# A change to a kernel

A Trainium2 kernel in Tile for eight cores. Each change is traced through the code before it is run; then its result is given, and at the end why.

## The inputs

From the reference program:

~~~python
kernel_name = 'mk_seq_postln_d1_jaxref_r4_7d7797'
~~~

The reference program's inputs, by name, type and shape, before any split over the cores:

~~~text
L0_attn_x: bfloat16 [4, 1024, 256]
L0_attn_w_qkv: bfloat16 [768, 256]
L0_attn_b_qkv: bfloat16 [768]
L0_attn_w_out: bfloat16 [256, 256]
L0_attn_b_out: bfloat16 [256]
L0_ffn_router_w: bfloat16 [256, 64]
L0_ffn_router_b: bfloat16 [64]
L0_ffn_w1: bfloat16 [64, 256, 64]
L0_ffn_b1: bfloat16 [64, 64]
L0_ffn_w2: bfloat16 [64, 64, 256]
L0_ffn_b2: bfloat16 [64, 256]
L0_ffn_sw1: bfloat16 [2, 256, 512]
L0_ffn_sb1: bfloat16 [2, 512]
L0_ffn_sw2: bfloat16 [2, 512, 256]
L0_ffn_sb2: bfloat16 [2, 256]
~~~

## The kernel

This version passes the check below.

~~~python
import concourse.bass as bass
from concourse import mybir
F32 = mybir.dt.float32
BF16 = mybir.dt.bfloat16
F16 = mybir.dt.float16
AF = mybir.ActivationFunctionType
ALU = mybir.AluOpType
AX = mybir.AxisListType.X
ENG = mybir.EngineType
P = 128
def input_shard_spec():
    return {"L0_attn_x": (("core_a", "core_b"), None, None)}
def kernel(tc, ins, outs):
    nc = tc.nc
    out = outs[0]
    x = ins["L0_attn_x"][:, :, :].rearrange("o s d -> (o s) d")
    with (
        tc.sbuf_pool(name="const", bufs=1) as cp,
        tc.sbuf_pool(name="work", bufs=3) as wp,
        tc.psum_pool(name="pss", bufs=3) as pss,
        tc.psum_pool(name="pso", bufs=2) as pso,
        tc.manual_schedule(engines={ENG.Activation, ENG.PE, ENG.SP, ENG.Pool}),
    ):
        ident = cp.tile([P, P], BF16, name="ident")
        warm = cp.tile([P, 512], BF16, name="warm")
        nc.vector.memset(warm[:], 0.0)
        nc.vector.memset(ident[:], 1.0)
        nc.gpsimd.affine_select(
            out=ident[:], in_=ident[:], compare_op=ALU.is_equal, fill=0.0, base=0, pattern=[[-1, P]], channel_multiplier=1
        )
        brqk = cp.tile([36, 4, 32], BF16, name="brqk")
        nc.vector.memset(brqk[:], 0.0)
        nc.vector.memset(brqk[0:4, :, 16:17], 1.0)
        wTp = cp.tile([P, 2, 2, 16, 32], BF16, name="wTp")
        nc.vector.memset(wTp[:, :, :, :, 16:32], 0.0)
        hv = nc.vector.partition_id() % 2
        idf = cp.tile([P, P], F16, name="idf")
        ngp = cp.tile([P, 4, 4, 4, 32], F16, name="ngp")
        va = cp.tile([P, 8, 16, 17], F16, name="va")
        mhalf = cp.tile([P, 2], F32, name="mhalf")
        xse = cp.tile([P, 2, 8, 17], F32, name="xse")
        cwT = cp.tile([66, 512], BF16, name="cwT")
        xs = cp.tile([P, 8, 256], BF16, name="xs")
        xres0 = cp.tile([P, 256], BF16, name="xres0")
        xa = x.rearrange("(a r) d -> r a d", a=2)
        wqkv = cp.tile([P, 6, 256], BF16, name="wqkv")
        wo = cp.tile([P, 2, 256], BF16, name="wo")
        brow = cp.tile([40, P], BF16, name="brow")
        bvc = cp.tile([P, 2, 1], BF16, name="bvc")
        bo_bc = cp.tile([P, 256], BF16, name="bo_bc")
        rw = cp.tile([P, 2, 64], BF16, name="rw")
        rb_bc = cp.tile([P, 64], BF16, name="rb_bc")
        w1s = cp.tile([P, 2, 64, 64], BF16, name="w1s")
        w2s = cp.tile([P, 32, 256], BF16, name="w2s")
        sw1s = cp.tile([P, 2, 2, 512], BF16, name="sw1s")
        sw2s = cp.tile([P, 2, 4, 256], BF16, name="sw2s")
        b2s = cp.tile([66, 256], BF16, name="b2s")
        scr = cp.tile([P, 1], BF16, name="scr")
        bqkv = ins["L0_attn_b_qkv"]
        nc.scalar.activation(scr[:], warm[:, 0:1], AF.Exp)
        nc.scalar.dma_start(out=wqkv[:], in_=ins["L0_attn_w_qkv"][:, :].rearrange("(t p) d -> p t d", p=P))
        nc.sync.dma_start(out=xs[:, 0:2, :], in_=xa[0:P, :, :])
        h = nc.sync.partition_id() % 2
        nc.sync.dma_start(
            out=xs[:, 2:5, :], in_=x[bass.ds(128 + h * 512, 384), :].rearrange("(t p) d -> p t d", p=P)
        )
        nc.sync.dma_start(
            out=xs[:, 5:8, :], in_=x[bass.ds(640 - h * 512, 384), :].rearrange("(t p) d -> p t d", p=P)
        )
        nc.gpsimd.dma_start(out=brqk[0:4, :, 0:16], in_=bqkv[256:512].rearrange("(u j d) -> u j d", j=4, d=16))
        nc.gpsimd.dma_start(out=brqk[32:36, :, 0:16], in_=bqkv[0:256].rearrange("(u j d) -> u j d", j=4, d=16))
        nc.gpsimd.tensor_copy(idf[:], ident[:])
        nc.gpsimd.memset(ngp[:].rearrange("p u t j c -> p (u t j c)"), 0.0)
        nc.gpsimd.memset(va[:, :, :, 16:17], 1.0)
        nc.gpsimd.memset(mhalf[:], -0.5)
        nc.gpsimd.memset(xse[64:128, :, :, :], 0.0)
        nc.gpsimd.memset(cwT[64:66, :], 1.0)
        nc.sync.dma_start(out=wo[:], in_=ins["L0_attn_w_out"][:, :].rearrange("(t p) d -> p t d", p=P))
        nc.sync.dma_start(out=bvc[:], in_=bqkv[512:768].rearrange("(k p o) -> p k o", p=P, o=1))
        nc.sync.dma_start(out=bo_bc[:], in_=ins["L0_attn_b_out"][:].partition_broadcast(P))
        for a in range(2):
            nc.sync.dma_start(out=xres0[a * 64 : a * 64 + 64, :], in_=xa[bass.ds(h * 64, 64), a, :])
        nc.sync.dma_start(out=rw[:], in_=ins["L0_ffn_router_w"][:, :].rearrange("(p k) e -> p k e", k=2))
        nc.sync.dma_start(out=rb_bc[:], in_=ins["L0_ffn_router_b"][:].partition_broadcast(P))
        nc.sync.dma_start(out=brow[0:32, :], in_=ins["L0_ffn_b1"][:, :].rearrange("(m e) h -> m (e h)", e=2))
        nc.sync.dma_start(out=brow[32:40, :], in_=ins["L0_ffn_sb1"][:, :].rearrange("s (c p) -> (s c) p", p=P))
        nc.sync.dma_start(out=sw1s[:], in_=ins["L0_ffn_sw1"][:, :, :].rearrange("s (p k) h -> p s k h", k=2))
        nc.sync.dma_start(out=sw2s[:], in_=ins["L0_ffn_sw2"][:, :, :].rearrange("s (c p) d -> p s c d", p=P))
        nc.sync.dma_start(out=b2s[0:64, :], in_=ins["L0_ffn_b2"][:, :])
        nc.sync.dma_start(out=b2s[64:66, :], in_=ins["L0_ffn_sb2"][:, :])
        w1v = ins["L0_ffn_w1"][:, :, :].rearrange("e (p k) h -> p k e h", k=2)
        w2v = ins["L0_ffn_w2"][:, :, :].rearrange("e h d -> (e h) d").rearrange("(m p) d -> p m d", p=P)
        for i in range(4):
            for k in range(2):
                nc.sync.dma_start(out=w1s[:, k, i * 16 : i * 16 + 16, :], in_=w1v[:, k, i * 16 : i * 16 + 16, :])
            nc.sync.dma_start(out=w2s[:, i * 8 : i * 8 + 8, :], in_=w2v[:, i * 8 : i * 8 + 8, :])
        wTv = cp.tile([P, 2, 256], BF16, name="wTv")
        woT = cp.tile([P, 2, 256], BF16, name="woT")
        xT = cp.tile([P, 2, 1024], BF16, name="xT")
        xTo = cp.tile([P, 2, P], BF16, name="xTo")
        bcol = cp.tile([P, 40], F32, name="bcol")
        bqk = cp.tile([P, 8], F32, name="bqk")
        pw = pso.tile([P, 512], F32, name="pw", tag="o")
        for i in range(7):
            nc.tensor.matmul(pw[:], lhsT=warm[:, 0:P], rhs=warm[:], start=True, stop=True)
        pt = pss.tile([P, 2, 1024], BF16, name="pt", tag="s")
        for k in range(2):
            for t in range(6):
                nc.tensor.transpose(pt[:, k, t * P : t * P + P], wqkv[:, t, k * P : k * P + P], ident[:])
        def w_copy(cp_, k):
            cp_(
                wTp[:, k, :, :, 0:16].rearrange("p s a d -> p (s a) d"),
                pt[:, k, 0:512].rearrange("p (a d) -> p a d", d=16),
            )
        def x_transposes(c):
            px = pss.tile([P, 2, 1024], BF16, name="px", tag="s")
            for k in range(2):
                for t in range(4):
                    nc.tensor.transpose(
                        px[:, k, t * P : t * P + P], xs[:, c * 4 + t, k * P : k * P + P], ident[:]
                    )
            nc.scalar.copy(xT[:, 0, c * 512 : c * 512 + 512], px[:, 0, 0:512])
            nc.vector.tensor_copy(xT[:, 1, c * 512 : c * 512 + 512], px[:, 1, 0:512])
        w_copy(nc.scalar.copy, 0)
        w_copy(nc.vector.tensor_copy, 1)
        x_transposes(0)
        x_transposes(1)
        nc.vector.tensor_copy(
            xTo[:].rearrange("p k (a s r) -> p k a s r", a=2, s=1),
            xT[:, :, 0:256].rearrange("p k (a s r) -> p k a s r", a=2, s=2)[:, :, :, bass.ds(hv, 1), :],
        )
        pb_ = pso.tile([P, 1024], BF16, name="pb_", tag="o")
        nc.tensor.transpose(pb_[:, 0:36], brqk[:].rearrange("r j c -> r (j c)"), ident[0:36, 0:36])
        nc.vector.tensor_copy(bqk[:, 4:8], pb_[:, 0:4])
        nc.vector.tensor_scalar(bqk[:, 0:4], pb_[:, 32:36], 0.25, None, ALU.mult)
        qa = cp.tile([P, 4, 512], F16, name="qa")
        qb = cp.tile([P, 4, 512], F16, name="qb")
        kT = cp.tile([P, 4, 1024], F16, name="kT")
        kT8 = kT[:].rearrange("p u (t k) -> p u t k", k=P)
        def q_proj(u):
            pq = pso.tile([P, 512], F32, name="pq", tag="o")
            for k in range(2):
                lq = wTp[:, k, 0, 4 * u : 4 * u + 4, :].rearrange("p a d -> p (a d)")
                nc.tensor.matmul(
                    pq[:, 0:P], lhsT=lq, rhs=xTo[:, k, :], start=(k == 0), stop=False, skip_group_check=True
                )
                nc.tensor.matmul(
                    pq[:, P:512], lhsT=lq, rhs=xT[:, k, 256:640], start=False, stop=(k == 1), skip_group_check=True
                )
            if u < 2:
                nc.vector.tensor_scalar(qa[:, u, :], pq[:], 0.25, bqk[:, u : u + 1], ALU.mult, ALU.add)
            else:
                nc.scalar.activation(qa[:, u, :], pq[:], AF.Identity, bias=bqk[:, u : u + 1], scale=0.25)
        def k_proj(u):
            pk = pss.tile([P, 2, 512], F32, name="pk", tag="s")
            for c in range(2):
                for k in range(2):
                    nc.tensor.matmul(
                        pk[:, c, :],
                        lhsT=wTp[:, k, 1, 4 * u : 4 * u + 4, :].rearrange("p a d -> p (a d)"),
                        rhs=xT[:, k, c * 512 : c * 512 + 512],
                        start=(k == 0),
                        stop=(k == 1),
                    )
            kb = bqk[:, 4 + u : 5 + u]
            if u < 2:
                nc.scalar.activation(kT[:, u, 0:512], pk[:, 0, :], AF.Identity, bias=kb)
                nc.vector.tensor_scalar(kT[:, u, 512:1024], pk[:, 1, :], kb, None, ALU.add)
            else:
                nc.scalar.activation(kT[:, u, :], pk[:].rearrange("p c q -> p (c q)"), AF.Identity, bias=kb)
        def v_proj(c):
            pv = pss.tile([P, 4, 256], F32, name="pv", tag="s")
            for i in range(4):
                for k in range(2):
                    nc.tensor.matmul(
                        pv[:, i, :],
                        lhsT=xT[:, k, (4 * c + i) * P : (4 * c + i) * P + P],
                        rhs=wTv[:, k, :],
                        start=(k == 0),
                        stop=(k == 1),
                    )
            nc.scalar.copy(
                va[:, 4 * c : 4 * c + 4, :, :].rearrange("p t a d -> p (t a) d")[:, :, 0:16],
                pv[:].rearrange("p t (a d) -> p (t a) d", d=16),
            )
        bvr = cp.tile([P, 2, P], BF16, name="bvr")
        nc.gpsimd.tensor_copy(bvr[:], bvc[:].to_broadcast([P, 2, P]))
        bo2 = cp.tile([P, 256], F32, name="bo2")
        xr = cp.tile([P, 4, 256], F32, name="xr")
        def side_consts():
            po = pso.tile([P, 1024], BF16, name="po", tag="o")
            for t in range(2):
                for k in range(2):
                    nc.tensor.transpose(
                        po[:, k * 256 + t * P : k * 256 + t * P + P], wo[:, t, k * P : k * P + P], ident[:]
                    )
            nc.tensor.transpose(po[:, 512:552], brow[:], ident[0:40, 0:40])
            nc.scalar.copy(woT[:].rearrange("p k d -> p (k d)"), po[:, 0:512])
            nc.scalar.copy(bcol[:], po[:, 512:552])
        def side_consts2():
            pbv = pso.tile([P, 512], F32, name="pbv", tag="o")
            for k in range(2):
                nc.tensor.matmul(pbv[:, 0:256], lhsT=bvr[:, k, :], rhs=woT[:, k, :], start=(k == 0), stop=(k == 1))
            nc.vector.tensor_tensor(bo2[:], pbv[:, 0:256], bo_bc[:], ALU.add)
            nc.gpsimd.tensor_tensor(xr[:, 0, :], xres0[:], bo2[:], ALU.add)
            for t in range(1, 4):
                nc.gpsimd.tensor_tensor(xr[:, t, :], xs[:, t + 1, :], bo2[:], ALU.add)
        mB = cp.tile([P, 2, 4, 2], F32, name="mB")
        mC = cp.tile([64, 2, 2, 4], F32, name="mC")
        ob = cp.tile([P, 4, 256], F16, name="ob")
        def max_steps(c, g):
            steps = []
            def far(jj, part):
                ka = 256 + 384 * part
                ps = pss.tile([P, 2, 512], F32, name="psx", tag="s")
                for ui in range(2):
                    for j2 in range(2):
                        r = (2 * jj + j2) * 32
                        nc.tensor.matmul(
                            ps[ui * 64 : ui * 64 + 64, j2, 0:384],
                            lhsT=qa[r : r + 32, 2 * g + ui, 0:64],
                            rhs=kT[r : r + 32, 2 * g + ui, ka : ka + 384],
                            start=True,
                            stop=True,
                            tile_position=(r, ui * 64),
                        )
                nc.vector.tensor_reduce(
                    mB[:, g, 2 * jj : 2 * jj + 2, part], ps[:, :, 0:384], AX, ALU.max, negate=True
                )
            def far_end():
                nc.vector.tensor_tensor(mB[:, g, :, 0], mB[:, g, :, 0], mB[:, g, :, 1], ALU.min)
                for ui in range(2):
                    nc.vector.tensor_copy(mC[:, g, ui, :], mB[ui * 64 : ui * 64 + 64, g, :, 0])
            def near(u, jj):
                ps = pss.tile([P, 2, 2, 256], F32, name="ps1", tag="s")
                for t2 in range(2):
                    t = 2 * c + t2
                    for j2 in range(2):
                        r = (2 * jj + j2) * 32
                        nc.tensor.matmul(
                            ps[:, j2, t2, :].rearrange("p (a k) -> p a k", a=2),
                            lhsT=qa[r : r + 32, u, t * P : t * P + P],
                            rhs=kT8[r : r + 32, u, 0 : t + 2 : t + 1, :],
                            start=True,
                            stop=True,
                        )
                nc.vector.tensor_reduce(
                    ngp[:, u, 2 * c : 2 * c + 2, 2 * jj : 2 * jj + 2, 16].rearrange("p t j -> p j t"),
                    ps[:],
                    AX,
                    ALU.max,
                    negate=True,
                )
            if c == 0:
                for jj in range(2):
                    for part in range(2):
                        steps.append(lambda jj=jj, part=part: far(jj, part))
            for ui in range(2):
                for jj in range(2):
                    def st(u=2 * g + ui, jj=jj, first=(ui == 0 and jj == 0)):
                        near(u, jj)
                        if first and c == 0:
                            far_end()
                    steps.append(st)
            return steps
        def max_insert(c, g):
            if c == 0:
                nc.vector.tensor_tensor(
                    ngp[0:64, 2 * g : 2 * g + 2, 0, :, 16],
                    ngp[0:64, 2 * g : 2 * g + 2, 0, :, 16],
                    mC[:, g, :, :],
                    ALU.min,
                )
            pg = pss.tile([P, 2, 256], F32, name="pg", tag="s")
            for ui in range(2):
                u = 2 * g + ui
                nc.tensor.matmul(
                    pg[:, ui, :],
                    lhsT=idf[:],
                    rhs=qa[:, u, c * 256 : c * 256 + 256],
                    start=(ui == 0),
                    stop=False,
                    skip_group_check=True,
                )
            for ui in range(2):
                u = 2 * g + ui
                for t2 in range(2):
                    nc.tensor.matmul(
                        pg[:, ui, t2 * P : t2 * P + P],
                        lhsT=ngp[:, u, 2 * c + t2, :, :].rearrange("p j c -> p (j c)"),
                        rhs=idf[:],
                        start=False,
                        stop=True,
                        skip_group_check=True,
                    )
            nc.scalar.copy(qb[:, 2 * g : 2 * g + 2, c * 256 : c * 256 + 256], pg[:])
        def scores(pieces):
            w = sum(q1 - q0 for _, _, _, q0, q1 in pieces[0])
            ps = pss.tile([P, 2, 512], F32, name="ps2", tag="s")
            off = 0
            for i in range(len(pieces[0])):
                for j2 in range(2):
                    j, u, kt, q0, q1 = pieces[j2][i]
                    nc.tensor.matmul(
                        ps[:, j2, off : off + q1 - q0],
                        lhsT=kT[j * 32 : j * 32 + 32, u, kt * P : kt * P + P],
                        rhs=qb[j * 32 : j * 32 + 32, u, q0:q1],
                        start=True,
                        stop=True,
                    )
                off += q1 - q0
            pT = wp.tile([P, 2, 512], F16, name="pT", bufs=6)
            nc.scalar.activation(pT[:, :, 0:w], ps[:, :, 0:w], AF.Exp)
            return pT
        def attend_steps(c, g):
            st = {}
            own = [(2 * c + t2 + 1, (2 * c + t2) * P) for t2 in range(2)]
            def views():
                if "pos" not in st:
                    pos = pso.tile([P, 512], F32, name="pos", tag="o")
                    st["pos"] = pos
                    st["pov"] = pos[:, 0:272].rearrange("p (t a d) -> p t a d", t=2, a=8)
                    st["pox"] = pos[:, 272:408].rearrange("p (j d) -> p j d", j=4)
                return st["pov"], st["pox"]
            def near_s(u, jj):
                st[u, jj] = scores(
                    [
                        [(j, u, 0, c * 256, c * 256 + 256)] + [(j, u, kt, q0, q0 + P) for kt, q0 in own]
                        for j in (2 * jj, 2 * jj + 1)
                    ]
                )
            def near_v(u, jj):
                first = "pos" not in st
                pov, _ = views()
                pA = st[u, jj]
                for j2 in range(2):
                    j = 2 * jj + j2
                    for t2 in range(2):
                        for i, kt in enumerate((0, own[t2][0])):
                            nc.tensor.matmul(
                                pov[:, t2, (u % 2) * 4 + j, :],
                                lhsT=pA[:, j2, i * 256 + t2 * P : i * 256 + t2 * P + P],
                                rhs=va[:, kt, 4 * u + j, :],
                                start=first,
                                stop=False,
                                skip_group_check=True,
                            )
                            first = False
            def far_s(jj, kts):
                st["x", jj, kts] = scores(
                    [
                        [(j, 2 * g + ui, kt, 0, 64) for kt in kts for ui in range(2)]
                        for j in (2 * jj, 2 * jj + 1)
                    ]
                )
            def far_v(jj, kts):
                _, pox = views()
                pX = st["x", jj, kts]
                for j2 in range(2):
                    j = 2 * jj + j2
                    for i, kt in enumerate(kts):
                        nc.tensor.matmul(
                            pox[:, j, :].rearrange("p (a d) -> p a d", a=2),
                            lhsT=pX[:, j2, i * P : i * P + P],
                            rhs=va[:, kt, 8 * g : 8 * g + 8, :].rearrange("p (a j) d -> p j a d", a=2)[:, j, :, :],
                            start=False,
                            stop=False,
                            skip_group_check=True,
                        )
            def close():
                pov, pox = views()
                rd = wp.tile([P, 2, 8], F32, name="rd")
                obv = ob[:, 2 * c : 2 * c + 2, g * P : g * P + P].rearrange("p t (a d) -> p t a d", d=16)
                if c == 0:
                    for ui in range(2):
                        nc.vector.tensor_copy(
                            xse[0:64, g, ui * 4 : ui * 4 + 4, :],
                            pox[ui * 64 : ui * 64 + 64, :, ui * 17 : ui * 17 + 17],
                        )
                    s0 = wp.tile([P, 8, 17], F32, name="s0")
                    nc.vector.tensor_tensor(s0[:], pov[:, 0, :, :], xse[:, g, :, :], ALU.add)
                    srcs = [s0[:], pov[:, 1, :, :]]
                    for t2 in range(2):
                        nc.vector.reciprocal(rd[:, t2, :], srcs[t2][:, :, 16])
                        nc.vector.tensor_tensor(
                            obv[:, t2, :, :],
                            srcs[t2][:, :, 0:16],
                            rd[:, t2, :].unsqueeze(2).to_broadcast([P, 8, 16]),
                            ALU.mult,
                        )
                else:
                    nc.vector.reciprocal(rd[:], pov[:, :, :, 16])
                    nc.vector.tensor_tensor(
                        obv, pov[:, :, :, 0:16], rd[:].unsqueeze(3).to_broadcast([P, 2, 8, 16]), ALU.mult
                    )
            pairs = []
            for ui in range(2):
                for jj in range(2):
                    u = 2 * g + ui
                    pairs.append((lambda u=u, jj=jj: near_s(u, jj), lambda u=u, jj=jj: near_v(u, jj)))
            if c == 0:
                for jj in range(2):
                    for kts in ((2, 3, 4, 5), (6, 7)):
                        pairs.append(
                            (lambda jj=jj, kts=kts: far_s(jj, kts), lambda jj=jj, kts=kts: far_v(jj, kts))
                        )
            return pairs, close
        def attend(c, g, fill, per=1):
            pairs, close = attend_steps(c, g)
            fill = list(fill)
            prev = None
            for s, v in pairs:
                s()
                for _ in range(per):
                    if fill:
                        fill.pop(0)()
                if prev:
                    prev()
                prev = v
            for f in fill[:1]:
                f()
            prev()
            close()
            for f in fill[1:]:
                f()
        oT = cp.tile([P, 2, 512], F16, name="oT")
        x1 = cp.tile([P, 4, 256], F16, name="x1")
        x1T = cp.tile([P, 2, 512], F16, name="x1T")
        mine0 = cp.tile([P, 2, 256], BF16, name="mine0")
        every0 = cp.tile([P, 8, 2, 256], BF16, name="every0")
        mine1 = [cp.tile([P, 256], BF16, name=f"mine1{t2}") for t2 in range(2)]
        every1 = [cp.tile([P, 8, 256], BF16, name=f"every1{t2}") for t2 in range(2)]
        cwd = [nc.dram_tensor(f"cwd{c}", [64, 256], BF16) for c in range(2)]
        cwb = [cp.tile([P, 32, 256], BF16, name=f"cwb{c}") for c in range(2)]
        def layernorm(dst, y):
            n = y.shape[1]
            st = wp.tile([P, n, 6], F32, name=f"st{n}")
            mv = wp.tile([P, n, 2], F32, name=f"mv{n}")
            for i in range(n):
                nc.vector.bn_stats(st[:, i, :], y[:, i, :])
            for i in range(n):
                nc.vector.bn_aggr(mv[:, i, :], st[:, i, :])
            ve = wp.tile([P, n], F32, name=f"ve{n}")
            nc.gpsimd.tensor_scalar(ve[:], mv[:, :, 1], 1e-5, None, ALU.add)
            rs = wp.tile([P, n], F32, name=f"rs{n}")
            nc.gpsimd.tensor_tensor(rs[:], ve[:], mhalf[:, 0:n], ALU.pow)
            for i in range(n):
                nc.vector.tensor_scalar(
                    dst[:, i, :], y[:, i, :], mv[:, i, 0:1], rs[:, i : i + 1], ALU.subtract, ALU.mult
                )
        def post_steps(c):
            ts = (2 * c, 2 * c + 1)
            sl = slice(c * 256, c * 256 + 256)
            st = {}
            def p1():
                pto = pss.tile([P, 2, 2, P], F16, name="pto", tag="s")
                for t in ts:
                    for k in range(2):
                        nc.tensor.transpose(pto[:, k, t % 2, :], ob[:, t, k * P : k * P + P], idf[:])
                nc.vector.tensor_copy(oT[:, :, sl], pto[:].rearrange("p k t q -> p k (t q)"))
            def p2():
                pa = pss.tile([P, 2, 256], F32, name="pa", tag="s")
                for t in ts:
                    for k in range(2):
                        nc.tensor.matmul(
                            pa[:, t % 2, :],
                            lhsT=oT[:, k, t * P : t * P + P],
                            rhs=woT[:, k, :],
                            start=(k == 0),
                            stop=(k == 1),
                        )
                y = wp.tile([P, 2, 256], F32, name="y")
                nc.vector.tensor_tensor(y[:], pa[:], xr[:, 2 * c : 2 * c + 2, :], ALU.add)
                layernorm(x1[:, 2 * c : 2 * c + 2, :], y[:])
            def p3():
                ptx = pss.tile([P, 2, 2, P], F16, name="ptx", tag="s")
                for t in ts:
                    for k in range(2):
                        nc.tensor.transpose(
                            ptx[:, k, t % 2, :], x1[:, t, :].rearrange("p (c k) -> p k c", k=2)[:, k, :], idf[:]
                        )
                nc.vector.tensor_copy(x1T[:, :, sl], ptx[:].rearrange("p k t q -> p k (t q)"))
            def r1():
                pl = pss.tile([P, 2, 64], F32, name="pl", tag="s")
                for t2 in range(2):
                    t = 2 * c + t2
                    for k in range(2):
                        nc.tensor.matmul(
                            pl[:, t2, :],
                            lhsT=x1T[:, k, t * P : t * P + P],
                            rhs=rw[:, k, :],
                            start=(k == 0),
                            stop=(k == 1),
                        )
                lg = wp.tile([P, 2, 64], F32, name="lg")
                nc.vector.tensor_tensor(lg[:], pl[:], rb_bc[:].unsqueeze(1).to_broadcast([P, 2, 64]), ALU.add)
                m8 = wp.tile([P, 2, 8], F32, name="m8")
                for t2 in range(2):
                    nc.vector.max(m8[:, t2, :], lg[:, t2, :])
                dl = wp.tile([P, 2, 64], F32, name="dl")
                nc.vector.tensor_tensor(dl[:], lg[:], m8[:, :, 0:1].to_broadcast([P, 2, 64]), ALU.subtract)
                z = wp.tile([P, 2, 64], F32, name="z")
                for t2 in range(2):
                    nc.vector.match_replace(z[:, t2, :], m8[:, t2, :], lg[:, t2, :], -3.0e38)
                sel = wp.tile([P, 2, 64], F32, name="sel")
                nc.vector.tensor_tensor(sel[:], z[:], lg[:], ALU.not_equal)
                st["dl"], st["sel"] = dl, sel
            def r2():
                sel = st["sel"]
                th = wp.tile([P, 2, 64], F32, name="th")
                nc.scalar.activation(th[:], st["dl"][:], AF.Tanh, scale=0.5)
                de = wp.tile([P, 2, 64], F32, name="de")
                nc.vector.tensor_scalar(de[:], th[:], -1.0, 1.0, ALU.mult, ALU.add)
                nc.vector.reciprocal(de[:], de[:])
                em = wp.tile([P, 2, 64], F32, name="em")
                nc.vector.scalar_tensor_tensor(em[:], th[:], 1.0, sel[:], ALU.add, ALU.mult)
                sm = wp.tile([P, 2], F32, name="sm")
                for t2 in range(2):
                    nc.vector.scalar_tensor_tensor(
                        em[:, t2, :], em[:, t2, :], 1.0, de[:, t2, :], ALU.mult, ALU.mult, accum_out=sm[:, t2 : t2 + 1]
                    )
                rc = wp.tile([P, 2], F32, name="rc")
                nc.vector.reciprocal(rc[:], sm[:])
                cw = wp.tile([P, 2, 64], BF16, name="cw")
                for t2 in range(2):
                    nc.vector.tensor_scalar(cw[:, t2, :], em[:, t2, :], rc[:, t2 : t2 + 1], None, ALU.mult)
                st["cw"] = cw
            def r3():
                pc = pss.tile([P, 2, P], BF16, name="pc", tag="s")
                for t2 in range(2):
                    nc.tensor.transpose(pc[0:64, t2, :], st["cw"][:, t2, :], ident[:])
                nc.vector.tensor_copy(
                    cwT[0:64, c * 256 : c * 256 + 256], pc[0:64, :, :].rearrange("p t q -> p (t q)")
                )
                nc.sync.dma_start(out=cwd[c][:, :], in_=cwT[0:64, c * 256 : c * 256 + 256])
                cv = cwd[c][:, :].rearrange("(m e) t -> e m t", e=2)
                for m0, m1 in ((0, 4), (4, 16), (16, 32)):
                    for e in range(2):
                        nc.sync.dma_start(
                            out=cwb[c][e * 64 : e * 64 + 64, m0:m1, :], in_=cv[e, m0:m1, :].partition_broadcast(64)
                        )
            return [p1, p2, p3, r1, r2, r3]
        def ffn_steps(c):
            sl = slice(c * 256, c * 256 + 256)
            st = {}
            def one(grp):
                shared = grp < 2
                ph = pss.tile([P, 4, 256], F32, name="ph", tag="s")
                for i in range(4):
                    mi = 4 * (grp - 2) + i
                    for k in range(2):
                        if shared:
                            lhsT = sw1s[:, grp, k, i * P : i * P + P]
                        else:
                            lhsT = w1s[:, k, 2 * mi : 2 * mi + 2, :].rearrange("p e h -> p (e h)")
                        nc.tensor.matmul(ph[:, i, :], lhsT=lhsT, rhs=x1T[:, k, sl], start=(k == 0), stop=(k == 1))
                hs = wp.tile([P, 4, 256], BF16, name="hs")
                for i in range(4):
                    bi = 32 + 4 * grp + i if shared else 4 * (grp - 2) + i
                    nc.scalar.activation(hs[:, i, :], ph[:, i, :], AF.Silu, bias=bcol[:, bi : bi + 1])
                if not shared:
                    hw = wp.tile([P, 4, 256], BF16, name="hw")
                    m0 = 4 * (grp - 2)
                    nc.vector.tensor_tensor(hw[:], hs[:], cwb[c][:, m0 : m0 + 4, :], ALU.mult)
                    hs = hw
                st[grp] = hs
            def two(grp, tiles=(0, 1)):
                if grp == 0:
                    if c == 0:
                        acc = pso.tile([P, 2, 256], F32, name="acc", tag="o")
                        st["acc"] = [acc[:, 0, :], acc[:, 1, :]]
                        st["all"] = acc
                    else:
                        st["acc"] = [pso.tile([P, 256], F32, name=f"acc{t2}", tag="o")[:] for t2 in range(2)]
                acc = st["acc"]
                for t2 in tiles:
                    for i in range(4):
                        w2 = sw2s[:, grp, i, :] if grp < 2 else w2s[:, 4 * (grp - 2) + i, :]
                        nc.tensor.matmul(
                            acc[t2],
                            lhsT=st[grp][:, i, t2 * P : t2 * P + P],
                            rhs=w2,
                            start=(grp == 0 and i == 0 and (t2 == 0 or c == 1)),
                            stop=(grp == 9 and i == 3),
                            skip_group_check=True,
                        )
                    if grp == 2:
                        t = 2 * c + t2
                        nc.tensor.matmul(
                            acc[t2],
                            lhsT=cwT[:, t * P : t * P + P],
                            rhs=b2s[:],
                            start=False,
                            stop=False,
                            skip_group_check=True,
                        )
                    if grp == 1 and c == 1:
                        nc.tensor.matmul(
                            acc[t2], lhsT=idf[:], rhs=x1[:, 2 + t2, :], start=False, stop=False, skip_group_check=True
                        )
            def close(t2=None):
                if c == 0:
                    z2 = wp.tile([P, 2, 256], F32, name="y")
                    nc.vector.tensor_tensor(z2[:], st["all"][:], x1[:, 0:2, :], ALU.add)
                    layernorm(mine0[:], z2[:])
                else:
                    layernorm(mine1[t2][:].unsqueeze(1), st["acc"][t2].unsqueeze(1))
            return [lambda i=i: one(i) for i in range(10)], two, close
        of = out[:, :, :].rearrange("b s d -> (b s) d")
        o4 = of.rearrange("(r t p) d -> p r t d", r=8, t=4)
        o64 = of.rearrange("(b s q p) d -> s p b q d", b=4, s=2, q=8)
        k_proj(0)
        k_proj(1)
        q_proj(0)
        q_proj(1)
        nc.scalar.copy(wTv[:, 0, :], pt[:, 0, 512:768])
        nc.scalar.copy(wTv[:, 1, :], pt[:, 1, 512:768])
        mA0 = max_steps(0, 0)
        extra = [
            lambda: q_proj(2),
            lambda: k_proj(2),
            lambda: q_proj(3),
            lambda: k_proj(3),
            lambda: v_proj(0),
            lambda: v_proj(1),
            side_consts,
            side_consts2,
        ]
        mA0.pop(0)()
        for m, e in zip(mA0, extra):
            m()
            e()
        mA1 = max_steps(0, 1)
        mB0 = max_steps(1, 0)
        mB1 = max_steps(1, 1)
        mA1[0]()
        extra[7]()
        max_insert(0, 0)
        mA1[1]()
        attend(0, 0, mA1[2:] + mB0[0:1] + [lambda: max_insert(0, 1)])
        attend(0, 1, mB0[1:] + mB1[0:1] + [lambda: max_insert(1, 0)] + mB1[1:])
        pA = post_steps(0)
        pB = post_steps(1)
        attend(1, 0, [lambda: max_insert(1, 1), pA[0], pA[1]])
        attend(1, 1, [pA[2], pA[3], pA[4]])
        with tc.collective(
            replica_groups=[list(range(8))], shared_outs=[every0[:], every1[0][:], every1[1][:]], sems=3
        ) as cc:
            recv = cc.sems
            oneA, twoA, closeA = ffn_steps(0)
            oneB, twoB, closeB = ffn_steps(1)
            one = oneA + oneB
            two = [lambda i=i: twoA(i) for i in range(10)] + [lambda i=i: twoB(i) for i in range(7)]
            one[0]()
            pA[5]()
            one[1]()
            side = {2: pB[0], 3: pB[1], 5: pB[2], 6: pB[3], 7: pB[4], 8: pB[5]}
            for i in range(2, 20):
                if i in side:
                    side[i]()
                one[i]()
                if i - 2 < 17:
                    two[i - 2]()
                if i == 11:
                    closeA()
                    cc.remote_dma_broadcast_einops(
                        every0[:], mine0[:], remote_sem=recv[0], repeat="R p t d -> S p R t d"
                    )
                    cc.wait_inc(recv[0], 16, acquire=[every0[:]])
                    nc.sync.dma_start(out=o4[:, :, 1, :], in_=every0[:, :, 1, :])
                    for s in range(2):
                        for q in range(2):
                            nc.sync.dma_start(
                                out=o64[s, :, :, q, :],
                                in_=every0[s * 64 : s * 64 + 64, :, 0, :].rearrange("p (b h) d -> p h b d", b=4)[
                                    :, q, :, :
                                ],
                            )
            for t2 in range(2):
                for grp in (7, 8, 9):
                    twoB(grp, (t2,))
                closeB(t2)
                cc.remote_dma_broadcast_einops(
                    every1[t2][:], mine1[t2][:], remote_sem=recv[1 + t2], repeat="R p d -> S p R d"
                )
            for t2 in range(2):
                cc.wait_inc(recv[1 + t2], 16, acquire=[every1[t2][:]])
                nc.sync.dma_start(out=o4[:, :, 2 + t2, :], in_=every1[t2][:])
~~~

## The check

Each version is built for the chip and then run in the instruction-level simulator with its race detector on. The run must end, and the outputs must be finite and agree with the reference within bounds. A version can fail by a data race, a semaphore race, a deadlock, NaN or inf, wrong values, a read of memory that it has not written, or a refusal by the build. The simulator fills memory that was never written with NaN and refuses most reads of bytes that still belong to an earlier tile. Tile gives a tile its slot at its first write; tiles of one tag take their slots in the order in which the code first writes them, while other ready work may be reordered; a deadlock over slots is found when the kernel is built.

## Change 1, to the kernel above

~~~diff
--- before.py
+++ after.py
@@ -147,10 +147,7 @@
                 nc.tensor.matmul(
                     pq[:, P:512], lhsT=lq, rhs=xT[:, k, 256:640], start=False, stop=(k == 1), skip_group_check=True
                 )
-            if u < 2:
-                nc.vector.tensor_scalar(qa[:, u, :], pq[:], 0.25, bqk[:, u : u + 1], ALU.mult, ALU.add)
-            else:
-                nc.scalar.activation(qa[:, u, :], pq[:], AF.Identity, bias=bqk[:, u : u + 1], scale=0.25)
+            nc.scalar.activation(qa[:, u, :], pq[:], AF.Identity, bias=bqk[:, u : u + 1], scale=0.25)
         def k_proj(u):
             pk = pss.tile([P, 2, 512], F32, name="pk", tag="s")
             for c in range(2):
@@ -163,7 +160,7 @@
                         stop=(k == 1),
                     )
             kb = bqk[:, 4 + u : 5 + u]
-            if u < 2:
+            if u == 0:
                 nc.scalar.activation(kT[:, u, 0:512], pk[:, 0, :], AF.Identity, bias=kb)
                 nc.vector.tensor_scalar(kT[:, u, 512:1024], pk[:, 1, :], kb, None, ALU.add)
             else:
@@ -231,6 +228,12 @@
                 nc.vector.tensor_tensor(mB[:, g, :, 0], mB[:, g, :, 0], mB[:, g, :, 1], ALU.min)
                 for ui in range(2):
                     nc.vector.tensor_copy(mC[:, g, ui, :], mB[ui * 64 : ui * 64 + 64, g, :, 0])
+                nc.vector.tensor_tensor(
+                    ngp[0:64, 2 * g : 2 * g + 2, 0, :, 16],
+                    ngp[0:64, 2 * g : 2 * g + 2, 0, :, 16],
+                    mC[:, g, :, :],
+                    ALU.min,
+                )
             def near(u, jj):
                 ps = pss.tile([P, 2, 2, 256], F32, name="ps1", tag="s")
                 for t2 in range(2):
@@ -251,26 +254,19 @@
                     ALU.max,
                     negate=True,
                 )
+            for ui in range(2):
+                for jj in range(2):
+                    steps.append(lambda u=2 * g + ui, jj=jj: near(u, jj))
             if c == 0:
                 for jj in range(2):
                     for part in range(2):
-                        steps.append(lambda jj=jj, part=part: far(jj, part))
-            for ui in range(2):
-                for jj in range(2):
-                    def st(u=2 * g + ui, jj=jj, first=(ui == 0 and jj == 0)):
-                        near(u, jj)
-                        if first and c == 0:
-                            far_end()
-                    steps.append(st)
+                        def st(jj=jj, part=part):
+                            far(jj, part)
+                            if jj == 1 and part == 1:
+                                far_end()
+                        steps.append(st)
             return steps
         def max_insert(c, g):
-            if c == 0:
-                nc.vector.tensor_tensor(
-                    ngp[0:64, 2 * g : 2 * g + 2, 0, :, 16],
-                    ngp[0:64, 2 * g : 2 * g + 2, 0, :, 16],
-                    mC[:, g, :, :],
-                    ALU.min,
-                )
             pg = pss.tile([P, 2, 256], F32, name="pg", tag="s")
             for ui in range(2):
                 u = 2 * g + ui
@@ -405,24 +401,6 @@
                             (lambda jj=jj, kts=kts: far_s(jj, kts), lambda jj=jj, kts=kts: far_v(jj, kts))
                         )
             return pairs, close
-        def attend(c, g, fill, per=1):
-            pairs, close = attend_steps(c, g)
-            fill = list(fill)
-            prev = None
-            for s, v in pairs:
-                s()
-                for _ in range(per):
-                    if fill:
-                        fill.pop(0)()
-                if prev:
-                    prev()
-                prev = v
-            for f in fill[:1]:
-                f()
-            prev()
-            close()
-            for f in fill[1:]:
-                f()
         oT = cp.tile([P, 2, 512], F16, name="oT")
         x1 = cp.tile([P, 4, 256], F16, name="x1")
         x1T = cp.tile([P, 2, 512], F16, name="x1T")
@@ -543,6 +521,7 @@
         def ffn_steps(c):
             sl = slice(c * 256, c * 256 + 256)
             st = {}
+            last = c == 1
             def one(grp):
                 shared = grp < 2
                 ph = pss.tile([P, 4, 256], F32, name="ph", tag="s")
@@ -554,16 +533,22 @@
                         else:
                             lhsT = w1s[:, k, 2 * mi : 2 * mi + 2, :].rearrange("p e h -> p (e h)")
                         nc.tensor.matmul(ph[:, i, :], lhsT=lhsT, rhs=x1T[:, k, sl], start=(k == 0), stop=(k == 1))
-                hs = wp.tile([P, 4, 256], BF16, name="hs")
+                hs = wp.tile([P, 4, 256], BF16, name="hs", bufs=5)
                 for i in range(4):
                     bi = 32 + 4 * grp + i if shared else 4 * (grp - 2) + i
                     nc.scalar.activation(hs[:, i, :], ph[:, i, :], AF.Silu, bias=bcol[:, bi : bi + 1])
-                if not shared:
-                    hw = wp.tile([P, 4, 256], BF16, name="hw")
+                st[grp] = hs
+            def mul(grp):
+                if grp >= 2:
+                    hs = st[grp]
+                    hw = wp.tile([P, 4, 256], BF16, name="hw", bufs=5)
                     m0 = 4 * (grp - 2)
-                    nc.vector.tensor_tensor(hw[:], hs[:], cwb[c][:, m0 : m0 + 4, :], ALU.mult)
-                    hs = hw
-                st[grp] = hs
+                    n = 2 if last and grp == 9 else 4
+                    for i in range(0, 4, n):
+                        nc.vector.tensor_tensor(
+                            hw[:, i : i + n, :], hs[:, i : i + n, :], cwb[c][:, m0 + i : m0 + i + n, :], ALU.mult
+                        )
+                    st[grp] = hw
             def two(grp, tiles=(0, 1)):
                 if grp == 0:
                     if c == 0:
@@ -605,63 +590,102 @@
                     layernorm(mine0[:], z2[:])
                 else:
                     layernorm(mine1[t2][:].unsqueeze(1), st["acc"][t2].unsqueeze(1))
-            return [lambda i=i: one(i) for i in range(10)], two, close
+            return [lambda i=i: one(i) for i in range(10)], [lambda i=i: mul(i) for i in range(10)], two, close
         of = out[:, :, :].rearrange("b s d -> (b s) d")
         o4 = of.rearrange("(r t p) d -> p r t d", r=8, t=4)
         o64 = of.rearrange("(b s q p) d -> s p b q d", b=4, s=2, q=8)
+        mA0 = max_steps(0, 0)
+        mA1 = max_steps(0, 1)
+        mB0 = max_steps(1, 0)
+        mB1 = max_steps(1, 1)
         k_proj(0)
+        q_proj(0)
+        mA0[0]()
         k_proj(1)
-        q_proj(0)
+        mA0[1]()
         q_proj(1)
         nc.scalar.copy(wTv[:, 0, :], pt[:, 0, 512:768])
         nc.scalar.copy(wTv[:, 1, :], pt[:, 1, 512:768])
-        mA0 = max_steps(0, 0)
-        extra = [
-            lambda: q_proj(2),
-            lambda: k_proj(2),
-            lambda: q_proj(3),
-            lambda: k_proj(3),
-            lambda: v_proj(0),
-            lambda: v_proj(1),
-            side_consts,
-            side_consts2,
-        ]
-        mA0.pop(0)()
-        for m, e in zip(mA0, extra):
-            m()
-            e()
-        mA1 = max_steps(0, 1)
-        mB0 = max_steps(1, 0)
-        mB1 = max_steps(1, 1)
+        mA0[2]()
+        q_proj(2)
+        mA0[3]()
+        k_proj(2)
+        mA0[4]()
+        q_proj(3)
+        mA0[5]()
+        k_proj(3)
+        mA0[6]()
+        v_proj(0)
+        mA0[7]()
+        v_proj(1)
         mA1[0]()
-        extra[7]()
+        side_consts()
+        mA1[1]()
         max_insert(0, 0)
-        mA1[1]()
-        attend(0, 0, mA1[2:] + mB0[0:1] + [lambda: max_insert(0, 1)])
-        attend(0, 1, mB0[1:] + mB1[0:1] + [lambda: max_insert(1, 0)] + mB1[1:])
+        mA1[2]()
+        side_consts2()
         pA = post_steps(0)
         pB = post_steps(1)
-        attend(1, 0, [lambda: max_insert(1, 1), pA[0], pA[1]])
-        attend(1, 1, [pA[2], pA[3], pA[4]])
+        sA0, closeA0 = attend_steps(0, 0)
+        sA1, closeA1 = attend_steps(0, 1)
+        sB0, closeB0 = attend_steps(1, 0)
+        sB1, closeB1 = attend_steps(1, 1)
+        fill = mA1[3:] + mB0[0:2] + [lambda: max_insert(0, 1)]
+        fill += mB0[2:] + mB1[0:1] + [lambda: max_insert(1, 0)] + mB1[1:]
+        pend = []
+        for s, v in sA0:
+            s()
+            if fill:
+                fill.pop(0)()
+            if pend:
+                pend.pop(0)()
+            pend.append(v)
+        for i, (s, v) in enumerate(sA1):
+            s()
+            if fill:
+                fill.pop(0)()
+            pend.pop(0)()
+            if i == 0:
+                closeA0()
+            pend.append(v)
+        after = {
+            1: [lambda: max_insert(1, 1)],
+            2: [pA[0]],
+            3: [pA[1]],
+            6: [pA[2]],
+        }
+        for i, (s, v) in enumerate(sB0 + sB1):
+            s()
+            for f in after.get(i, []):
+                f()
+            pend.pop(0)()
+            if i == 0:
+                closeA1()
+            if i == 4:
+                closeB0()
+            pend.append(v)
+        pend.pop(0)()
+        closeB1()
         with tc.collective(
             replica_groups=[list(range(8))], shared_outs=[every0[:], every1[0][:], every1[1][:]], sems=3
         ) as cc:
             recv = cc.sems
-            oneA, twoA, closeA = ffn_steps(0)
-            oneB, twoB, closeB = ffn_steps(1)
+            oneA, mulA, twoA, closeA = ffn_steps(0)
+            oneB, mulB, twoB, closeB = ffn_steps(1)
             one = oneA + oneB
-            two = [lambda i=i: twoA(i) for i in range(10)] + [lambda i=i: twoB(i) for i in range(7)]
-            one[0]()
-            pA[5]()
-            one[1]()
-            side = {2: pB[0], 3: pB[1], 5: pB[2], 6: pB[3], 7: pB[4], 8: pB[5]}
-            for i in range(2, 20):
-                if i in side:
-                    side[i]()
+            mul = mulA + mulB
+            two = [lambda i=i: twoA(i) for i in range(10)] + [lambda i=i: twoB(i) for i in range(6)]
+            before = {1: [pA[3]], 2: [pA[4], two[0]], 3: [two[1]], 4: [pA[5], pB[0]], 5: [pB[1]], 7: [pB[2]], 8: [pB[3]]}
+            before |= {9: [pB[4]], 11: [pB[5]]}
+            for i in range(20):
+                for f in before.get(i, []):
+                    f()
                 one[i]()
-                if i - 2 < 17:
-                    two[i - 2]()
-                if i == 11:
+                for m in {2: (), 3: (), 4: (2, 3, 4)}.get(i, (i,)):
+                    mul[m]()
+                if i >= 6:
+                    two[i - 4]()
+                if i == 13:
                     closeA()
                     cc.remote_dma_broadcast_einops(
                         every0[:], mine0[:], remote_sem=recv[0], repeat="R p t d -> S p R t d"
@@ -676,13 +700,13 @@
                                     :, q, :, :
                                 ],
                             )
-            for t2 in range(2):
-                for grp in (7, 8, 9):
-                    twoB(grp, (t2,))
-                closeB(t2)
-                cc.remote_dma_broadcast_einops(
-                    every1[t2][:], mine1[t2][:], remote_sem=recv[1 + t2], repeat="R p d -> S p R d"
-                )
+            for grp, t2 in ((6, 0), (7, 0), (8, 0), (6, 1), (9, 0), (7, 1), (8, 1), (9, 1)):
+                twoB(grp, (t2,))
+                if grp == 9:
+                    closeB(t2)
+                    cc.remote_dma_broadcast_einops(
+                        every1[t2][:], mine1[t2][:], remote_sem=recv[1 + t2], repeat="R p d -> S p R d"
+                    )
             for t2 in range(2):
                 cc.wait_inc(recv[1 + t2], 16, acquire=[every1[t2][:]])
                 nc.sync.dma_start(out=o4[:, :, 2 + t2, :], in_=every1[t2][:])
~~~

### Trace

1. Hunks in order.
 - `q_proj`: the `qa` evacuation is always on ScalarE.
 - `k_proj`: the split evacuation of `pk` is kept only for u == 0; u == 1 uses one activation over 1024 columns.
 - `max_steps`: near steps come before far steps; `far_end` moves to the last far step and takes over the `ngp` min that `max_insert` held.
 - `attend` is removed; its callers are unrolled.
 - `ffn_steps`: `hs` and `hw` get bufs=5, and the `cwb` multiply becomes `mul`.
 - Driver: new order for the projections, max steps, attention and FFN; `two` lags by four; the tail runs (6,0),(7,0),(8,0),(6,1),(9,0),(7,1),(8,1),(9,1).

2. Evacuations. `qa[:, u, :]` from one PSUM bank, with `bias=bqk[:, u : u + 1], scale=0.25`, computes 0.25*pq + bias, the same formula as the removed VectorE line. `bqk` columns 0:4 and 4:8 are written before any projection. ScalarE may read PSUM and write an SBUF F16 tile, so the operands are legal.

3. Is any max step run before its q or k? For g=0 the list is near(0,0), near(0,1), near(1,0), near(1,1), then far (0,0), (0,1), (1,0), (1,1). `mA0[0]` and `mA0[1]` use u=0, after `k_proj(0)` and `q_proj(0)`. `mA0[2]` uses u=1, after both u=1 projections. The far steps `mA0[4]` to `mA0[7]` use u=0,1. `mA1[0]` and `mA1[1]` use u=2 and `mA1[2]` uses u=3, all after `k_proj(3)`. Every producer precedes.

4. Does `far_end` see complete data? It runs when `jj == 1 and part == 1`, so all four pieces of `mB[:, g]` are written, and all four nears have written `ngp` column 16. It writes `mC`, then takes the min into `ngp[0:64, ..., 0, :, 16]`. `max_insert(0, 0)` comes after `mA0[7]`. The late-bound names are held by `def st(jj=jj, part=part)` and by the near lambda's defaults.

5. Is the fill list exhausted in the right places? `mA1[3:]` has 5 entries, `mB0[0:2]` 2, then `max_insert(0, 1)`: the eighth entry. `sA0` has 4 near and 4 far pairs, so it pops exactly these eight, and `max_insert(0, 1)` follows far_end of g=1. `sA1` pops mB0[2], mB0[3], mB1[0], `max_insert(1, 0)`, then three mB1 steps: 7 in 8 trips. `max_insert(1, 0)` follows all four mB0. `max_insert(1, 1)` is issued at i=1 of the B loop; g=1, c=1 scores start at i=4. `qb` is therefore written before each score.

6. Slots of tag "s" (three of two banks). `pt` is held until the `wTv` copies, which come after `q_proj(1)`. Could the tiles between block? After pt, px, px come pk0, ps1, pk1, ps1. PE and Activation are in code order, and pk0 and ps1 are drained by operations that do not wait on `wTv`. Two slots can circulate while pt stays, since slots come from a free pool. px0 and px1 are drained by the xT copies before pk0's evacuation, so no cycle forms.

7. Slots of tag "o" (two). A0's `pos` is first written at trip 1 of sA0. At i=0 of sA1 the last v of A0 runs, then `closeA0()`, and A1's `pos` begins at i=1. The B loop does the same: `closeA1` at 0, `closeB0` at 4, with new tiles at 1 and 5. `closeB1` precedes `acc`. `acc` for c=0 is written by `two[0]` at i=2; `two[9]` runs at i=13 and then `closeA()`. `two[10]`, which needs both slots for B, runs at i=14. The order holds.

8. `hs`, five slots. hs0 to hs2 are written by i=2; `two[0]` runs before one[2] and `two[1]` before one[3]. hs2, hs3 and hs4 wait for mul at i=4; with hs0 and hs1 that is at most five, and hs0, hs1 are released by earlier PE work before hs5. For B, hs10 is released by `two[10]` at i=14 and hs11 by `two[11]` at i=15; the tiles from hs12 onward are released by their own mul. Even in strict rotation, hs15 follows i=14 and hs16 follows i=15.

9. `hw`, five slots. At i=4 come hw2, hw3, hw4; at i=5 hw5; at i=6 hw6 makes five, then `two[2]` frees hw2 and hw7 follows. For B, hw12 to hw16 fill five at i=16, then `two[12]` frees hw12 before hw17; i=18 uses the slot from `two[13]` and i=19 that from `two[14]`. `two` has 10+6 entries; `two[i - 4]` at i=19 is index 15, the last. Groups 6 to 9 for both tiles are in the tail, each once, with (9,t2) last for its tile.

10. FFN producers. `pA[5]` starts the `cwb[0]` DMAs at i=4, before mul(2,3,4) is traced; {2:(), 3:()} withholds the earlier multiplies. `two[2]` at i=6 reads `cwT`, written by the same r3. `pB[2]` writes x1T at i=7, before one[10]. `pB[5]` at i=11 precedes mul[12] at i=12. `twoB(1)` reads x1 of pB[1] from i=5. `pA[0]` at i=2 reads `ob` after `closeA1` at i=0; `pA[1]` reads `woT` and `xr` from the side steps; `pA[2]` at i=6 precedes one[0]. r1, r2 and r3 run at 1, 2, 4 for A and at 8, 9, 11 for B, so `st` keys exist. Group 9 of B multiplies in halves 0:2 and 2:4, covering all four.

11. Space. hs and hw grow by 8 KiB. With padding to 32 bytes the const tiles sum to 156256 bytes: 67776 plus 96 of padding for the loaded group, 6848 for wTv to bqk, 16384 for qa, qb, kT, 5632 for bvr, bo2, xr, 2176 for mB, mC, ob, 6144 for oT, x1, x1T, 18432 for mine and every, 32768 for cwb. The work pool: pT 12288, hs and hw 20480, y 6144, seven router tiles 10752, s0 1632, rd 192, m8, sm, rc 384, cw 768, layernorm 864; sum 53504. The total is 209760. The Trainium skill's SBUF page gives 224 KiB less 16 KiB of descriptor scratch, 212992 bytes. 3232 bytes remain; unseen builder reserves cannot be counted.

12. Tail and PSUM. acc0 and acc1 are separate tiles in separate banks, so `closeB(0)` reading one while PE continues (7,1) does not meet the same bank. Each start flag fires once per acc tile at grp 0. Each `every1[t2]` has its own `recv` semaphore, unchanged.

13. Weighing: no fault was found. The riskiest change is the deferred multiply over five hw slots, closed by `two[i - 4]()` starting at i=6; the SBUF total is tight but fits. The forecast is a pass.

Verdict before the run: it passes the check (chance of passing: 87 in 100).

### Result

The version passed the check.

## Why change 1 passed

A near version read memory that it had not written, or went out of bounds:

~~~text
concourse.bass_interp.WorkerFailure: Worker process crashed during simulation: 1 (exit code 1), 2 (exit code 1), 3 (exit code 1), 4 (exit code 1), 5 (exit code 1), 6 (exit code 1), 7 (exit code 1), 8 (exit code 1)
Worker 1 raised RuntimeError: Attempt to read data for sbuf tensor cwb0_256 (id: 55) accessed memory that's uninitialized
(The other workers' errors are in this exception's `raised`, and on stderr.)
~~~

From that version to this one:

~~~diff
--- before.py
+++ after.py
@@ -538,5 +538,8 @@
                     bi = 32 + 4 * grp + i if shared else 4 * (grp - 2) + i
                     nc.scalar.activation(hs[:, i, :], ph[:, i, :], AF.Silu, bias=bcol[:, bi : bi + 1])
-                if not shared:
+                st[grp] = hs
+            def mul(grp):
+                if grp >= 2:
+                    hs = st[grp]
                     hw = wp.tile([P, 4, 256], BF16, name="hw", bufs=5)
                     m0 = 4 * (grp - 2)
@@ -546,6 +549,5 @@
                             hw[:, i : i + n, :], hs[:, i : i + n, :], cwb[c][:, m0 + i : m0 + i + n, :], ALU.mult
                         )
-                    hs = hw
-                st[grp] = hs
+                    st[grp] = hw
             def two(grp, tiles=(0, 1)):
                 if grp == 0:
@@ -589,5 +591,5 @@
                 else:
                     layernorm(mine1[t2][:].unsqueeze(1), st["acc"][t2].unsqueeze(1))
-            return [lambda i=i: one(i) for i in range(10)], two, close
+            return [lambda i=i: one(i) for i in range(10)], [lambda i=i: mul(i) for i in range(10)], two, close
         of = out[:, :, :].rearrange("b s d -> (b s) d")
         o4 = of.rearrange("(r t p) d -> p r t d", r=8, t=4)
@@ -669,7 +671,8 @@
         ) as cc:
             recv = cc.sems
-            oneA, twoA, closeA = ffn_steps(0)
-            oneB, twoB, closeB = ffn_steps(1)
+            oneA, mulA, twoA, closeA = ffn_steps(0)
+            oneB, mulB, twoB, closeB = ffn_steps(1)
             one = oneA + oneB
+            mul = mulA + mulB
             two = [lambda i=i: twoA(i) for i in range(10)] + [lambda i=i: twoB(i) for i in range(6)]
             before = {1: [pA[3]], 2: [pA[4], two[0]], 3: [two[1]], 4: [pA[5], pB[0]], 5: [pB[1]], 7: [pB[2]], 8: [pB[3]]}
@@ -679,4 +682,6 @@
                     f()
                 one[i]()
+                for m in {2: (), 3: (), 4: (2, 3, 4)}.get(i, (i,)):
+                    mul[m]()
                 if i >= 6:
                     two[i - 4]()
~~~

The easiest place to break is the first read of `cwb[0]`. Only `r3`, which is `pA[5]`, fills that tile, by `nc.sync.dma_start`, and the driver calls it at i=4. The multiply of group 2 could already run at i=2.

Here `one` stores only the Silu result, and `mul` holds the read of `cwb[c]`. The table `{2: (), 3: (), 4: (2, 3, 4)}` withholds groups 2 and 3 until `before[4]` has called `pA[5]`. For the second half, `pB[5]` at i=11 precedes `mul[12]` at i=12.

In the near version the multiply stood inside `one`, so one[2] and one[3] were written ahead of `pA[5]`. Its message names `cwb0_256` as uninitialized, which fits exactly these lines. The unchanged kernel also multiplied inside `one`, but called `pA[5]()` before one[1].

The deciding rule comes from the language description and the message: dependencies follow the accesses as they are traced, so a read written before its producer does not wait for it (the later write waits for the read instead), and the simulator refuses most reads of bytes never written, this multiply's read of `cwb[0]` among them.

On a chip. No chip run of this version is shown, and a pass in the simulator leaves that open.

The trace in hindsight. The forecast was right. Step 10 decided it: "before mul(2,3,4) is traced". One number is false: step 11's "67776 plus 96 of padding". The three small tiles `mhalf`, `bvc` and `scr` hold 14 bytes and occupy 96, so the split is 67790 plus 82; the sum 67872, the total 209760 and the remaining 3232 all recount. Step 13 names the slots as the riskiest change, while the near version failed at the `cwb` read; its slot claim is not false. Step 11 left builder reserves open; the clean build settles that the space fits, as well as steps 6 to 9 on slots.

To carry over. When a reordering moves a producer later in a Tile kernel's traced order, run the driver loop by trip number and check that each tile's first reader is still written after the call that fills it, for both halves.
